# A change to a kernel

A Trainium2 kernel in raw Bass. Each change is traced through the code before it is run; then its result is given, and at the end why.

## The inputs

From the reference program:

~~~python
kernel_name = 'mk_lm_tower_d1_tok_ids1024_r4_a6d61a'
~~~

The reference program's inputs, by name, type and shape:

~~~text
x: int32 [8, 256]
L0_tok_emb: float32 [8000, 256]
L0_tok_pos_emb: float32 [1024, 256]
L0_tok_A_diag: float32 [4, 64]
L0_tok_B: float32 [4, 256, 64]
L0_tok_C: float32 [4, 64, 256]
L0_tok_D: float32 [4, 256, 256]
L0_tok_w1: float32 [4, 256, 1024]
L0_tok_b1: float32 [4, 1024]
L0_tok_w2: float32 [4, 1024, 256]
L0_tok_b2: float32 [4, 256]
L0_tok_ln1_s: float32 [4, 256]
L0_tok_ln1_b: float32 [4, 256]
L0_tok_ln2_s: float32 [4, 256]
L0_tok_ln2_b: float32 [4, 256]
L0_tok_lnf_s: float32 [256]
L0_tok_lnf_b: float32 [256]
L0_attn_Wq: float32 [256, 256]
L0_attn_Wk: float32 [256, 256]
L0_attn_Wv: float32 [256, 256]
L0_attn_Wo: float32 [256, 256]
L0_attn_gamma: float32 [16]
L0_ffn_wqkv: float32 [2, 256, 1536]
L0_ffn_q_scale: float32 [2, 64]
L0_ffn_k_scale: float32 [2, 64]
L0_ffn_wo: float32 [2, 512, 256]
L0_ffn_ln_g: float32 [2, 256]
L0_ffn_ln_b: float32 [2, 256]
L0_ffn_w1: float32 [2, 256, 1364]
L0_ffn_b1: float32 [2, 1364]
L0_ffn_w2: float32 [2, 682, 256]
L0_ffn_b2: float32 [2, 256]
~~~

## The kernel

This version passes the check below. Parts that the changes do not touch are left out, as marked.

~~~python
import concourse.bass as bass
from concourse import mybir
from contextlib import ExitStack
import numpy as np
F32 = mybir.dt.float32
F32R = mybir.dt.float32r
I32 = mybir.dt.int32
U32 = mybir.dt.uint32
ALU = mybir.AluOpType
ACT = mybir.ActivationFunctionType
AX = mybir.AxisListType
ds = bass.ds
P = 128
NT = 16
# ... lines 15 to 18 left out
DC = D // P
# ... lines 20 to 32 left out
def tower_phase(nc, sems, X, dram, raw, wa):
    L, S, F = 4, 64, 1024
    FC = F // P
# ... lines 36 to 40 left out
    with ExitStack() as ctx:
# ... lines 42 to 50 left out
        raw_2 = sb("raw_2", [P, FC, D])
# ... lines 52 to 60 left out
        w2_hi = sb("w2_hi", [P, FC, D], F32R)
        w2_lo = sb("w2_lo", [P, FC, D], F32R)
# ... lines 63 to 127 left out
        def front_parts(eng, l):
# ... lines 129 to 133 left out
            eng.tensor_tensor(b_cat[:, :, S:2 * S], raw_b[:, :, :], b_cat[:, :, 0:S].bitcast(F32), ALU.subtract)
            eng.tensor_tensor(c_cat[:, :], raw_c[:, :], c_top[:, :].bitcast(F32), ALU.subtract)
            eng.tensor_tensor(d_lo[:, :, :], raw_d[:, :, :], d_hi[:, :, :].bitcast(F32), ALU.subtract).then_inc(front_split, 1)
# ... lines 137 to 140 left out
        def sync(sp, early):
            sp.dma_start(ids[:, :], dram["x"].rearrange("s (t p) -> p (s t)", p=P)).then_inc(s_ids, 16)
            for l in range(L):
# ... lines 144 to 158 left out
                sp.dma_start(raw_2[:, :, :], dram["L0_tok_w2"][l].rearrange("(c p) s -> p c s", p=P)).then_inc(raw_w2, 16)
# ... lines 160 to 169 left out
        def tensor(pe, early):
# ... lines 171 to 179 left out
            def state_in(l, g):
# ... lines 181 to 185 left out
                for c in range(DC):
                    pe.matmul(ps_u[:, 0, :], b_cat[:, c, :], nh[0][:, c, :], start=(c == 0), stop=False, skip_group_check=True)
                    mm = pe.matmul(ps_u[0:S, 0, :], b_cat[:, c, 0:S], nl[0][:, c, :], start=False, stop=(c == DC - 1), skip_group_check=True)
# ... lines 189 to 192 left out
            def direct_first():
                for t in range(GT):
# ... lines 195 to 198 left out
                    for i, (a, w) in enumerate(passes):
                        pe.matmul(out, a, w, start=(t % 2 == 0 and i == 0), stop=False, skip_group_check=True)
            def state_first():
                pe.wait_ge(hs_split, 1)
                pe.wait_ge(hs_twin, 1)
                for t in range(GT):
                    tok = slice(t * P, (t + 1) * P)
                    out = ps_t[:, t // 2, (t % 2) * D:(t % 2 + 1) * D]
                    pe.matmul(out, hs_hi[:, tok], c_hi[:, :], start=False, stop=False, skip_group_check=True)
                    mm = pe.matmul(out, hs_cat[:, tok], c_cat[:, :], start=False, stop=(t % 2 == 1), skip_group_check=True)
                mm.then_inc(y_full, 1)
            def state_out(l, g):
# ... lines 211 to 213 left out
                for t in range(GT):
# ... lines 215 to 219 left out
                    for i, (a, w) in enumerate(passes):
                        mm = pe.matmul(out, a, w, start=(t % 2 == 0 and i == 0),
                                       stop=(t % 2 == 1 and i == len(passes) - 1), skip_group_check=True)
# ... lines 223 to 236 left out
            def output(l, g, j):
# ... lines 238 to 243 left out
                for t in range(GT):
                    tok = slice(t * P, (t + 1) * P)
                    out = ps_o[:, t // 2, (t % 2) * D:(t % 2 + 1) * D]
                    pe.matmul(out, g_hi[:, j % 4, tok], w2_hi[:, j, :], start=(j == 0 and t % 2 == 0), stop=False, skip_group_check=True)
                    pe.matmul(out, g_hi[:, j % 4, tok], w2_lo[:, j, :], start=False, stop=False, skip_group_check=True)
                    mm = pe.matmul(out, g_lo[:, j % 4, tok], w2_hi[:, j, :], start=False,
                                   stop=(j == FC - 1 and t % 2 == 1), skip_group_check=True)
# ... lines 251 to 300 left out
        def scalar(act, early):
# ... lines 302 to 310 left out
            def state_hi(l, g):
                act.wait_ge(scanned, num(l, g) + 2)
                act.activation(hs_hi[:, :], hs[:, :], ACT.Copy).then_inc(hs_hi_done, 1)
                act.activation(hs_cat[0:S, :], hs[0:S, :], ACT.Copy).then_inc(hs_twin, 1)
            def gelu(l, g, j):
# ... lines 316 to 321 left out
                act.activation(g_hi[:, j % 4, :], gf[:, j % 2, :], ACT.Copy).then_inc(g_hi_done, 1)
            def take_ln(l, count):
                act.activation(ln_cur[:, :, :], ln_all[:, :, ds(l * DC, DC)], ACT.Copy).then_inc(cur_ready, 1)
                act.wait_ge(cur_ready, count)
            def take_fb(l, count):
                act.activation(fb_cur[:, :], fb_all[:, ds(l * FC, FC)], ACT.Copy).then_inc(cur_ready, 1)
                act.wait_ge(cur_ready, count)
            def w1_hi_part(l, j, used):
# ... lines 330 to 332 left out
                act.activation(w1_hi[:, :, j * P:(j + 1) * P], raw_1[:, :, j * P:(j + 1) * P], ACT.Copy).then_inc(w1_h, 1)
            def w2_hi_part(l, j, used):
# ... lines 335 to 337 left out
                act.activation(w2_hi[:, j, :], raw_2[:, j, :], ACT.Copy).then_inc(w2_h, 1)
            def step(l, g, front, early=None):
# ... lines 340 to 365 left out
                if isinstance(l, int):
                    act.wait_ge(wa_raw, 16 * 7)
                    act.activation(wa_parts[g][0], wa_parts[g][2], ACT.Copy).then_inc(wa_h, 1)
# ... lines 369 to 382 left out
            act.activation(ln_cur[:, :, :], ps_o[:, 0, 0:NLN].rearrange("p (k m) -> p k m", k=4)[:, :, 0:DC], ACT.Copy).then_inc(cur_ready, 1)
            act.activation(ln_all[:, :, :], ps_o[:, 0, 0:NLN].rearrange("p (k m) -> p k m", k=4), ACT.Copy).then_inc(vec_read, 1)
            act.activation(fb_all[:, :], ps_o[:, 0, NLN:NLN + NFB], ACT.Copy).then_inc(vec_read, 1)
# ... lines 386 to 400 left out
        def vector(dve, early):
# ... lines 402 to 418 left out
            def norm(k, l, g):
# ... lines 420 to 422 left out
                for t in range(GT):
                    ins = dve.tensor_scalar(xn[k][:, t, :], X[:, GT * g + t, :], mv[k][:, t, 0:1], rs[k][:, t:t + 1],
                                            ALU.subtract, ALU.mult)
                ins.then_inc(xn_ready[k], 1)
            def spread_lo(k, l, g):
                n = num(l, g)
                for c in range(DC):
                    dve.wait_ge(nf_done[k], n * DC + c + 2)
                    dve.tensor_tensor(nl[k][:, c, :], nf[k][:, c, :], nh[k][:, c, :].bitcast(F32),
                                      ALU.subtract).then_inc(n_split[k], 1)
# ... lines 433 to 436 left out
            def state_lo(l, g):
                n = num(l, g)
                dve.wait_ge(hs_hi_done, n + 1)
                dve.tensor_tensor(hs_cat[S:2 * S, :], hs[0:S, :], hs_hi[0:S, :].bitcast(F32), ALU.subtract).then_inc(hs_split, 1)
# ... lines 441 to 447 left out
            def gelu_lo(l, g, j):
                n = num(l, g) * FC + j
                dve.wait_ge(g_hi_done, n + 1)
                dve.tensor_tensor(g_lo[:, j % 4, :], gf[:, j % 2, :], g_hi[:, j % 4, :].bitcast(F32),
                                  ALU.subtract).then_inc(g_split, 1)
# ... lines 453 to 549 left out
            def spread_first(k):
# ... lines 551 to 556 left out
                for c in range(DC):
                    dve.tensor_tensor(nl[k][:, c, :], nf[k][:, c, :], nh[k][:, c, :].bitcast(F32), ALU.subtract).then_inc(n_split[k], 1)
# ... lines 559 to 587 left out
        def gpsimd(pool, early):
# ... lines 589 to 600 left out
            def w1_lo_part(l, j):
                pool.wait_ge(w1_h, l * FC + j + 1)
                col = slice(j * P, (j + 1) * P)
                pool.tensor_tensor(w1_lo[:, :, col], raw_1[:, :, col], w1_hi[:, :, col].bitcast(F32), ALU.subtract).then_inc(w1_split, 1)
            def w2_lo_part(l, j):
                pool.wait_ge(w2_h, l * FC + j + 1)
                pool.tensor_tensor(w2_lo[:, j, :], raw_2[:, j, :], w2_hi[:, j, :].bitcast(F32), ALU.subtract).then_inc(w2_split, 1)
            def step(l, g, front, ahead):
# ... lines 609 to 629 left out
                if isinstance(l, int):
                    pool.wait_ge(wa_h, g + 1)
                    hi, lo, whole = wa_parts[g]
                    pool.tensor_tensor(lo, whole, hi.bitcast(F32), ALU.subtract).then_inc(wa_l, 1)
# ... lines 634 to 665 left out
        return (sync, tensor, scalar, vector, gpsimd), dict(front=front_split, w1=w1_split, w2=w2_split, wa=wa_l, layers=L, chunks=FC)
def attention_phase(nc, sems, X, dram, wa, out, raw, qkv, tower):
    H, HD = 16, 16
    ROW = 64
# ... lines 670 to 672 left out
    M = NT // 2
    ST = 2
    STOK = ST * P
# ... lines 676 to 682 left out
    with ExitStack() as ctx:
# ... lines 684 to 713 left out
        ps = ctx.enter_context(nc.psum_tensor("a_ps", [P, 8, 512], F32))
# ... lines 715 to 730 left out
        def real(s):
            return 0 <= s < M
# ... lines 733 to 744 left out
        def tensor(pe):
# ... lines 746 to 751 left out
            def project(t, dst, lo, hi, full):
                tok = slice(t * P, (t + 1) * P)
                for c in range(DC):
                    pe.matmul(dst, nh[:, c, tok], w_hi[:, c, lo:hi], start=(c == 0), stop=False)
                    pe.matmul(dst, nh[:, c, tok], w_lo[:, c, lo:hi], start=False, stop=False)
                    mm = pe.matmul(dst, nl[:, c, tok], w_hi[:, c, lo:hi], start=False, stop=(c == DC - 1))
# ... lines 758 to 762 left out
            def first_values():
                for t in range(ST):
                    tok = slice(t * P, (t + 1) * P)
                    dst = ps[:, 1, t * D:(t + 1) * D]
                    cols = slice(2 * D, 3 * D)
                    for c in range(DC):
                        pe.matmul(dst, nh[:, c, tok], w_hi[:, c, cols], start=(t == 0 and c == 0), stop=False, skip_group_check=True)
                        pe.matmul(dst, nh[:, c, tok], w_lo[:, c, cols], start=False, stop=False, skip_group_check=True)
                        mm = pe.matmul(dst, nl[:, c, tok], w_hi[:, c, cols], start=False, stop=(t == ST - 1 and c == DC - 1), skip_group_check=True)
# ... lines 772 to 779 left out
            def distances(s, c, b):
# ... lines 781 to 786 left out
                for x in range(2):
                    rows = slice(ROW * x, ROW * x + ROW)
                    pe.matmul(ps[:, 2 * b + x, 0:2 * P], kt[rows, c, t1:t1 + P], qt[rows, c, t0:t0 + 2 * P], start=True, stop=True)
                for x in range(2):
                    rows = slice(ROW * x, ROW * x + ROW)
                    mm = pe.matmul(ps[:, 2 * b + x, 2 * P:3 * P], kt[rows, c, t0:t0 + P], qt[rows, c, t0:t0 + P], start=True, stop=True)
                mm.then_inc(d_full, 1)
            def values(s, q, b):
# ... lines 795 to 798 left out
                for late in range(2):
                    for j in range(QUAD):
                        h = QUAD * q + j
                        slot = h % SLOTS
                        dst = ps[32 * j:32 * j + 32, 2 * b + q // 2, (q % 2) * STOK:(q % 2 + 1) * STOK]
                        if late:
                            mm = pe.matmul(dst[:, 0:P], v[:, t0, h, :], e[:, slot, 2 * P:3 * P], start=False, stop=True, skip_group_check=True)
                        else:
                            pe.matmul(dst, v[:, t0 + 1, h, :], e[:, slot, 0:2 * P], start=True, stop=False, skip_group_check=True)
                mm.then_inc(pv_done, 1)
            def project_out(s, b):
                pe.wait_ge(ot_split, 2 * s + 2)
                for t in range(ST):
                    dst = ps[:, 2 * b, t * D:(t + 1) * D]
                    tok = slice(t * P, (t + 1) * P)
                    for q in range(HQ):
                        pe.matmul(dst, ot_hi[:, q, tok], wo_hi[:, q, :], start=(t == 0 and q == 0), stop=False, skip_group_check=True)
                        pe.matmul(dst, ot_hi[:, q, tok], wo_lo[:, q, :], start=False, stop=False, skip_group_check=True)
                        mm = pe.matmul(dst, ot_lo[:, q, tok], wo_hi[:, q, :], start=False, stop=(t == ST - 1 and q == HQ - 1), skip_group_check=True)
# ... lines 818 to 959 left out
        def scalar(act):
            def spread(s, b):
# ... lines 962 to 964 left out
                act.activation(nh[:, :, :].rearrange("p c t -> p (c t)"), ps[:, b, :], ACT.Copy).then_inc(nh_done, 1)
# ... lines 966 to 970 left out
            def query_hi(s, t, b):
# ... lines 972 to 975 left out
                act.activation(qs[t][:, :, 0:HD], q, ACT.Copy)
                act.activation(qs[t][:, :, HD:2 * HD], q, ACT.Copy).then_inc(q_hi, 1)
            def key_hi(s, t, b):
# ... lines 979 to 982 left out
                act.activation(ks[t][:, :, 0:HD], k, ACT.Copy, scale=-2.0)
                act.activation(ks[t][:, :, 2 * HD:3 * HD], k, ACT.Copy, scale=-2.0).then_inc(k_hi, 1)
            def keep_values(s, t, b):
# ... lines 986 to 988 left out
                act.activation(v[:, s % 2 * ST + t, :, 0:HD], ps[:, 2 * b, 0:D].rearrange("p (h d) -> p h d", h=H), ACT.Copy).then_inc(v_done, 1)
            def turned_q(s, t, b):
# ... lines 991 to 994 left out
                act.activation(qt[:, :, tok], ps[:, 2 * b:2 * b + 2, :].rearrange("p b (h t) -> p (b h) t", t=P), ACT.Copy).then_inc(qt_done, 1)
            def turned_k(s, t, b):
# ... lines 997 to 1000 left out
                act.activation(kt[:, :, tok], ps[:, 2 * b:2 * b + 2, :].rearrange("p b (h t) -> p (b h) t", t=P), ACT.Copy).then_inc(kt_done[t], 1)
# ... lines 1002 to 1012 left out
            def output_hi(s, k, b):
# ... lines 1014 to 1016 left out
                act.activation(ot_hi[:, 2 * k:2 * k + 2, :].rearrange("p q t -> p (q t)"), ps[:, 2 * b + k, :], ACT.Copy).then_inc(ot_h, 1)
            def qkv_first(k):
                act.wait_ge(s_qkv, 16)
                act.activation(qkv_part(qkv[0], k), qkv_raw(k), ACT.Copy).then_inc(qkv_h, 1)
# ... lines 1021 to 1061 left out
            def first_kept(t):
                act.wait_ge(v_full, 2)
                act.activation(v[:, t, :, 0:HD], ps[:, 1, t * D:(t + 1) * D].rearrange("p (h d) -> p h d", h=H), ACT.Copy).then_inc(v_done, 1)
# ... lines 1065 to 1089 left out
        def vector(dve):
# ... lines 1091 to 1104 left out
            def norm_apply(s, k):
# ... lines 1106 to 1108 left out
                for t in range(ST):
                    ins = dve.tensor_scalar(xn[k][:, t, :], X[:, ST * s + t, :], mv[k][:, t, 0:1], rs[k][:, t:t + 1], ALU.subtract, ALU.mult)
                ins.then_inc(xn_ready[k], 1)
            def split_x(s, b):
                dve.wait_ge(nh_done, s + 1)
                dve.tensor_tensor(nl[:, :, :].rearrange("p c t -> p (c t)"), ps[:, b, :], nh[:, :, :].rearrange("p c t -> p (c t)").bitcast(F32),
                                  ALU.subtract).then_inc(n_split, 1)
# ... lines 1116 to 1120 left out
            def stack(s, t, b):
# ... lines 1122 to 1132 left out
                dve.tensor_tensor(qs[t][:, :, 2 * HD:3 * HD], q, qs[t][:, :, 0:HD].bitcast(F32), ALU.subtract)
                dve.wait_ge(k_hi, n + 1)
                dve.scalar_tensor_tensor(ks[t][:, :, HD:2 * HD], k, -2.0, ks[t][:, :, 0:HD].bitcast(F32), ALU.mult, ALU.subtract).then_inc(qk_read, 1)
                dve.wait_ge(nrm_hi, n + 1)
                dve.tensor_tensor(qs[t][:, :, 3 * HD + 1:3 * HD + 2], nrm[t][:, 0:H].unsqueeze(2),
                                  qs[t][:, :, 3 * HD:3 * HD + 1].bitcast(F32), ALU.subtract)
                dve.tensor_tensor(ks[t][:, :, 3 * HD + 3:3 * HD + 4], nrm[t][:, H:2 * H].unsqueeze(2),
                                  ks[t][:, :, 3 * HD + 2:3 * HD + 3].bitcast(F32), ALU.subtract).then_inc(stacked, 1)
# ... lines 1141 to 1153 left out
            def output_lo(s, k, b):
                dve.wait_ge(ot_h, 2 * s + k + 1)
                dve.tensor_tensor(ot_lo[:, 2 * k:2 * k + 2, :].rearrange("p q t -> p (q t)"), ps[:, 2 * b + k, :],
                                  ot_hi[:, 2 * k:2 * k + 2, :].rearrange("p q t -> p (q t)").bitcast(F32), ALU.subtract).then_inc(ot_split, 1)
# ... lines 1158 to 1215 left out
            def opening(g, k):
                if g == NG - 2:
                    if k == 0:
                        dve.wait_ge(tower["front"], tower["layers"])
                        dve.wait_ge(tower["w1"], tower["layers"] * tower["chunks"])
                        dve.wait_ge(tower["w2"], tower["layers"] * tower["chunks"])
# ... lines 1222 to 1259 left out
        def gpsimd(pool):
# ... lines 1261 to 1278 left out
            def qkv_rest(k):
                pool.wait_ge(qkv_h, k + 1)
                pool.tensor_tensor(qkv_part(qkv[1], k), qkv_raw(k), qkv_part(qkv[0], k).bitcast(F32), ALU.subtract).then_inc(qkv_l, 1)
# ... lines 1282 to 1352 left out
def window_opening(nc, ctx):
    L, H, HD, INNER, HID = 2, HEADS3, HD3, HEADS3 * HD3, 682
    FC = -(-HID // P)
    IC = INNER // P
    ST = 2
    STOK = ST * P
# ... lines 1359 to 1362 left out
    raw_2 = sb("raw_2", [P, FC, D])
# ... lines 1364 to 1384 left out
    return raw_o, raw_2, ln_all, b1_all, b2_all, tab, neghalf, ident, mask, x0_st, x0_mv, x0_ve, x0_rs, xs, ah, al, ss, sc, lg, y0, ya, yb, rn
def window_phase(nc, sems, X, dram, out, raw, qkv, opening, done):
    L, H, HD, INNER, HID = 2, HEADS3, HD3, HEADS3 * HD3, 682
    FC = -(-HID // P)
    HIDP = FC * P
    FULL = (FC - 1) * P
    LAST, UP = HID - FULL, P // 2
    IC = INNER // P
    ST = 2
    STOK = ST * P
    NSQ = NT // ST
    M = L * NSQ
# ... lines 1397 to 1402 left out
    with ExitStack() as ctx:
# ... lines 1404 to 1412 left out
        raw_o, raw_2, ln_all, b1_all, b2_all, tab, neghalf, ident, mask, x0_st, x0_mv, x0_ve, x0_rs, xs, ah, al, ss, sc, lg, y0, ya, yb, rn = opening
        scl = raw_2[:, 0:2, :].rearrange("p c n -> p (c n)").rearrange("p (i u x) -> p i u x", i=2, u=2)
# ... lines 1415 to 1421 left out
        w2_hi = sb("w2_hi", [P, FC, D], F32R)
        w2_lo = sb("w2_lo", [P, FC, D], F32R)
# ... lines 1424 to 1441 left out
        gate = sb("gate", [P, FC, STOK])
        last_a = sb("last_a", [P, STOK])
        nf = gate[:, 0:DC, :]
        HS = 3
        h_hi = sb("h_hi", [P, HS, STOK], F32R)
        h_lo = sb("h_lo", [P, HS, STOK], F32R)
# ... lines 1448 to 1453 left out
        RB = (3, 1, 0, 2)
        names = ("h_out h_in_0 h_in_1 b2_added stored vec ident maskz mask pad padp fill raw_qkv raw_o raw_2 raw_1 hi_qkv hi_o hi_2 hi_1 "
# ... lines 1456 to 1458 left out
                 "moved turner t2_full nf_done split2 g_full gelu_done a_full gated h_hi h_split h_used xb x_out")
        S = {x: sem(x) for x in names.split()}
        def xt(m, t):
            return X[:, ST * (m % NSQ) + t, :]
        def x2(m):
            return X[:, ST * (m % NSQ):ST * (m % NSQ) + ST, :].rearrange("p t d -> p (t d)")
        def real(m):
            return 0 <= m < M
        def by_matmul(m):
            return M - 2 <= m < M
        def two(u):
            return slice(2 * u % SLOTS, 2 * u % SLOTS + 2)
        def half_of(m):
            return slice(m % 2 * STOK, m % 2 * STOK + STOK)
        out_v = out.rearrange("s (t p) d -> p (s t) d", p=P)
        def sync(sp):
            def load_ow(l):
                if l:
                    sp.wait_ge(S["split_o"], 1)
                    sp.wait_ge(S["split_2"], 1)
# ... lines 1479 to 1485 stand in the diff
            def load_1(l):
                if l:
                    sp.wait_ge(S["split_qkv"], 3)
                w1 = dram["L0_ffn_w1"][l].rearrange("(c p) (u n) -> p c u n", p=P, u=2)
                for u in range(2):
                    sp.dma_start(raw_1[:, :, u, 0:FULL], w1[:, :, u, 0:FULL]).then_inc(S["raw_1"], 16)
                for u in range(2):
                    sp.dma_start(raw_1[:, :, 1, FULL + UP * u:FULL + UP * u + LAST], w1[:, :, u, FULL:HID]).then_inc(S["raw_1"], 16)
            def store(f):
                sp.wait_ge(S["x_out"], f + 1)
                q = ST * (f - NSQ)
                sp.dma_start(out_v[:, q:q + ST, :], X[:, q:q + ST, :]).then_inc(S["stored"], 16)
            def load_h(f):
                if f < NSQ + 2:
                    sp.wait_ge(S["split_o"], 2)
                else:
                    sp.wait_ge(S["xb"], f - 1)
                q = ST * (f - NSQ)
# ... lines 1504 to 1511 left out
            def prefetch():
# ... lines 1513 to 1525 left out
                for i in range(L):
                    for u in range(2):
                        b1 = dram["L0_ffn_b1"][i, u * HID:(u + 1) * HID]
                        sp.dma_start(b1_all[:, i, u, 0:FC - 1], b1[0:(FC - 1) * P].rearrange("(c p) -> p c", p=P)).then_inc(S["vec"], 16)
                        for row in range(0, UP * u + 1, UP):
                            sp.dma_start(b1_all[row:row + LAST, i, u, FC - 1:FC], b1[FULL:HID].rearrange("(p c) -> p c", c=1)).then_inc(S["vec"], 16)
# ... lines 1532 to 1577 left out
        def tensor(pe):
# ... lines 1579 to 1605 left out
            def scores(u):
# ... lines 1607 to 1613 left out
                for x in range(2):
                    rows = slice(HD * x, HD * x + HD)
                    pe.matmul(ps_d[:, x, 0:P], qt[rows, c, t0:t1], kt[rows, c, t0:t1], start=True, stop=True)
                for x in range(2):
                    rows = slice(HD * x, HD * x + HD)
                    mm = pe.matmul(ps_d[:, x, P:SC], qt[rows, c, t1:t2], kt[rows, c, t0:t2], start=True, stop=True)
# ... lines 1620 to 1626 left out
            def values(u):
# ... lines 1628 to 1633 left out
                for late in range(2):
                    for x in range(2):
                        slot = (2 * u + x) % PTS
                        vs = slice((2 * c + x) * HD, (2 * c + x + 1) * HD)
                        dst = ps_a[HD * x:HD * x + HD, 0, :]
                        if late:
                            mm = pe.matmul(dst[:, P:2 * P], v[:, t0 + 1, vs], pt[:, slot, 2 * P:3 * P], start=False, stop=True, skip_group_check=True)
                        else:
                            pe.matmul(dst[:, 0:2 * P], v[:, t0, vs], pt[:, slot, 0:2 * P], start=True, stop=False, skip_group_check=True)
                mm.then_inc(S["pv_done"], 1)
            def project_out(o, b):
# ... lines 1645 to 1647 left out
                for t in range(ST):
                    dst = ring[:, RB[b], t * D:(t + 1) * D]
                    tok = slice(o % 2 * STOK + t * P, o % 2 * STOK + (t + 1) * P)
                    for c in range(IC):
                        pe.matmul(dst, ot_hi[:, c, tok], wo_hi[:, c, :], start=(t == 0 and c == 0), stop=False, skip_group_check=True)
                        pe.matmul(dst, ot_hi[:, c, tok], wo_lo[:, c, :], start=False, stop=False, skip_group_check=True)
                        mm = pe.matmul(dst, ot_lo[:, c, tok], wo_hi[:, c, :], start=False, stop=(t == ST - 1 and c == IC - 1), skip_group_check=True)
                mm.then_inc(S["y_full"], 1)
            def shift_rows(o):
                pe.wait_ge(S["turner"], 3)
                pe.wait_ge(S["x_mid"], o + 1)
                pe.wait_ge(S["sm_done"], H * M)
                xg = X[:, ST * (o % NSQ):ST * (o % NSQ) + ST, P:D]
                dst = ps_d[:, o % 2, 0:STOK].rearrange("p (t d) -> p t d", d=P)
                pe.matmul(dst, down[:, :], xg, start=True, stop=False, skip_group_check=True)
                pe.matmul(dst[:, 1, :], carry[:, :], xg[:, 0, :], start=False, stop=True, skip_group_check=True).then_inc(S["moved"], 1)
# ... lines 1664 to 1669 left out
            def hidden_in(f, j, u, b, full):
                if j == 0:
                    pe.wait_ge(S["split2"], f + 1)
                    if f in (0, NSQ):
                        pe.wait_ge(S["split_1"], 2 * (f // NSQ) + 2 - u)
                chunks = (j,) if u == 0 and j == FC - 2 else (j, j + 1)
                for j in chunks:
                    dst = ring[:, RB[b], j % 2 * STOK:(j % 2 + 1) * STOK]
                    cols = slice(j * P, (j + 1) * P)
                    for c in range(DC):
                        pe.matmul(dst, w1_hi[:, c, u, cols], nh[:, c, :], start=(j % 2 == 0 and c == 0), stop=False, skip_group_check=True)
                        pe.matmul(dst, w1_lo[:, c, u, cols], nh[:, c, :], start=False, stop=False, skip_group_check=True)
                        mm = pe.matmul(dst, w1_hi[:, c, u, cols], nl[:, c, :], start=False, stop=(j == chunks[-1] and c == DC - 1), skip_group_check=True)
                mm.then_inc(S[full], 1)
            def hidden_out(f, j, b):
                if j == 0 and f in (0, NSQ):
                    pe.wait_ge(S["split_2"], f // NSQ + 1)
                pe.wait_ge(S["h_split"], FC * f + j + 1)
                for t in range(ST):
# ... lines 1689 to 1696 stand in the diff
                if real(g):
                    if real(c):
                        pe.wait_ge(S["v_done"], 2 * c + 1)
                    pe.wait_ge(S["gelu_done"], FC * g + 2)
                    hidden_in(g, 2, 0, 3, "a_full")
                if real(d):
                    values(NU * d + 0)
                    turn_p(H * d + 3)
                if real(b):
                    pe.wait_ge(S["split1"], b + 1)
                    pe.wait_ge(S["split1"], b + 1)
                    project(b, 0, 0, 0, "q_full")
                if last_output:
                    last_output()
                if real(c):
                    if real(g):
                        pe.wait_ge(S["gated"], FC * g + 4)
                    pe.wait_ge(S["v_done"], 2 * c + 1)
# ... lines 1715 to 1848 left out
                    pe.wait_ge(S["q_read"], 2 * b + 2)
                    project(b, 1, 2, 2, "v_full")
                if real(c):
                    turn_p(H * c + 2)
                if real(b):
                    if real(f):
                        pe.wait_ge(S["gated"], FC * f + 2)
                    pe.wait_ge(S["k_read"], 2 * b + 1)
                    pe.wait_ge(S["kscaled"], 2 * b + 1)
                    turn(0, 1, 1, "ks_full")
            def turn_first():
                pe.wait_ge(S["ident"], 2)
                pe.wait_ge(done["relu"], H * (NSQ - 1) + 4)
                turn_in(0, 0)
            return half, turn_first
        def scalar(act):
            def hi_o(l):
                act.wait_ge(S["raw_o"], 16 * l + 16)
# ... lines 1867 to 1876 stand in the diff
                    act.wait_ge(S["vec"], 16 * NLOAD)
                    act.wait_ge(S["fill"], 1)
                act.wait_ge(S["raw_1"], 64 * l + 64)
                act.wait_ge(S["g_full" if u else "a_full"], NSQ * FC // 2 * l)
                cols = slice(0, FULL + (UP + LAST) * u)
                act.activation(w1_hi[:, :, u, cols], raw_1[:, :, u, cols], ACT.Copy).then_inc(S["hi_1"], 1)
            def hi_qkv(i, full):
                act.wait_ge(S["raw_qkv"], 16)
                act.wait_ge(S[full], 2 * NSQ)
                cols = slice(i * INNER, (i + 1) * INNER)
                act.activation(qkv_hi[:, :, cols], raw_qkv[:, :, cols], ACT.Copy).then_inc(S["hi_qkv"], 1)
            def spread(m, b):
                act.wait_ge(S["t1_full"], m + 1)
                if m:
                    act.wait_ge(S["v_full"], 2 * m)
                act.activation(ah[:, 0, :], ring[:, RB[b], 0:STOK], ACT.Copy)
                act.activation(ah[:, 1, 1:STOK], ring[:, RB[b], STOK:2 * STOK - 1], ACT.Copy).then_inc(S["ah_done"], 1)
            def keep_values(n, t, b):
# ... lines 1895 to 1897 left out
                act.activation(v[:, n % 2 * ST + t, :], ring[:, RB[b], :], ACT.Copy).then_inc(S["v_done"], 1)
# ... lines 1899 to 1910 left out
            def turned(n, t, i, b):
# ... lines 1912 to 1916 left out
                dst = kt if i else qt
                tok = slice(n % 2 * STOK + t * P, n % 2 * STOK + (t + 1) * P)
                act.activation(dst[:, :, tok], ring[:, RB[b], :].rearrange("p (c t) -> p c t", t=P), ACT.Copy).then_inc(S["kt_done" if i else "qt_done"], 1)
            def probabilities(k):
                act.wait_ge(S["sm_done"], k + 1)
                act.activation(pr[:, k % SLOTS, 0:P], pr[:, k % SLOTS, 0:P], ACT.Exp, scale=-1.0,
                               bias=mx[:, k % (2 * H), 0:1], accum_out=rsum[:, k % SLOTS, 0:1])
                act.activation(pr[:, k % SLOTS, P:SC], pr[:, k % SLOTS, P:SC], ACT.Exp, scale=-1.0,
                               bias=mx[:, k % (2 * H), 1:2], accum_out=rsum[:, k % SLOTS, 1:2]).then_inc(S["p_done"], 1)
            def output_hi(u):
                m, c = divmod(u, NU)
                act.wait_ge(S["pv_done"], u + 1)
                if c == 0 and m >= 2:
                    act.wait_ge(S["y_full"], m - 1)
                act.activation(ot_hi[:, c, half_of(m)], ps_a[:, 0, 0:STOK], ACT.Copy).then_inc(S["ot_h"], 1)
            def norm(f):
                act.wait_ge(S["nmr"], f + 1)
                act.wait_ge(S["t2_full"], f)
                for t in range(ST):
                    act.activation(xn[:, t, 0:P], xt(f, t)[:, 0:P], ACT.Identity, bias=nmr[:, t:t + 1], scale=rs[:, t:t + 1])
                    rows = ps_d[:, f % 2, t * P:(t + 1) * P] if by_matmul(f) else xs[:, f % 2, t, :]
                    ins = act.activation(xn[:, t, P:D], rows, ACT.Identity, bias=nmr[:, t:t + 1], scale=rs[:, t:t + 1])
                ins.then_inc(S["xn"], 1)
# ... lines 1940 to 1946 stand in the diff
                    s, b = (ln_all[:, k, l * DC + c:l * DC + c + 1] for k in range(2))
                    act.activation(nf[:, c, :], ring[:, RB[p], c * STOK:(c + 1) * STOK], ACT.Identity, bias=b, scale=s)
                    act.activation(nh[:, c, :], ring[:, RB[p], c * STOK:(c + 1) * STOK], ACT.Identity, bias=b, scale=s).then_inc(S["nf_done"], 1)
            def gelu(f, j, b):
# ... lines 1951 to 1956 stand in the diff
                    act.activation(gate[0:LAST, j, :], ring[UP:UP + LAST, RB[b], STOK:2 * STOK], ACT.Gelu,
                                   bias=b1_all[UP:UP + LAST, l, 1, j:j + 1]).then_inc(S["gelu_done"], 1)
                    return
                act.activation(gate[:, j, :], ring[:, RB[b], j % 2 * STOK:(j % 2 + 1) * STOK], ACT.Gelu,
                               bias=b1_all[:, f // NSQ, 1, j:j + 1]).then_inc(S["gelu_done"], 1)
            def hidden_hi(f, j):
# ... lines 1963 to 1969 stand in the diff
                    hidden_hi(g, 1)
                if real(d):
                    output_hi(NU * d + 0)
                if h == 5:
                    hi_1(0, 1)
                if real(b):
                    squares(b, 0, 0, 0)
                if real(g):
                    hidden_hi(g, 2)
                if real(d):
                    probabilities(H * d + 6)
                if real(b):
                    squares(b, 0, 1, 1)
                if real(d):
                    probabilities(H * d + 7)
                if real(c):
                    turned(c, 1, 0, 3)
                if real(d):
# ... lines 1988 to 2065 left out
        def vector(dve):
# ... lines 2067 to 2079 left out
            def x0_norm(g):
# ... lines 2081 to 2085 left out
                for t in range(GT):
                    xg = X[:, GT * g + t, :]
                    ins = dve.tensor_scalar(xg, xg, x0_mv[:, t, 0:1], x0_rs[:, t:t + 1], ALU.subtract, ALU.mult)
                ins.then_inc(S["x0"], 1)
            def split_in(m, b):
                dve.wait_ge(S["ah_done"], m + 1)
                dve.tensor_tensor(al[:, 0, :], ring[:, RB[b], 0:STOK], ah[:, 0, :].bitcast(F32), ALU.subtract)
                dve.tensor_tensor(al[:, 1, 1:STOK], ring[:, RB[b], STOK:2 * STOK - 1], ah[:, 1, 1:STOK].bitcast(F32), ALU.subtract).then_inc(S["split1"], 1)
            def rotate(n, t, i, b):
# ... lines 2095 to 2106 left out
                dst = m2[:, i, :].rearrange("p (h u d) -> p h u d", u=2, d=HD // 2)
                dve.wait_ge(S[f"ss_{i}"], 2 * n + t + 1)
                for u in range(2):
                    ins = dve.tensor_tensor(dst[:, :, u, :], src4[:, :, 1 - u, :], sn[:, u, :].unsqueeze(1).broadcast_to([P, H, HD // 2]), ALU.mult)
# ... lines 2111 to 2146 left out
            def output_lo(u):
                m, c = divmod(u, NU)
                dve.wait_ge(S["ot_h"], u + 1)
                dve.tensor_tensor(ot_lo[:, c, half_of(m)], ps_a[:, 0, 0:STOK], ot_hi[:, c, half_of(m)].bitcast(F32), ALU.subtract).then_inc(S["ot_split"], 1)
# ... lines 2151 to 2158 left out
            def norm_stats(f):
                if by_matmul(f):
                    dve.wait_ge(S["moved"], f - (M - 2) + 1)
                else:
                    dve.wait_ge(S[f"shifted_{f % 2}"], 32 * (f // 2 + 1))
                for t in range(ST):
                    rows = ps_d[:, f % 2, t * P:(t + 1) * P] if by_matmul(f) else xs[:, f % 2, t, :]
                    ins = dve.bn_stats(st[:, f % 2, t, 1, :], rows)
# ... lines 2167 to 2173 left out
                dve.wait_ge(S["mv"], f + 1)
                if f:
                    dve.wait_ge(S["rs"], f)
                dve.tensor_scalar(ve[:, :], mv[:, :, 1], EPS, None, ALU.add).then_inc(S["ve"], 1)
            def norm_shift(f):
                dve.wait_ge(S["rs"], f + 1)
                if f:
                    dve.wait_ge(S["xn"], f)
                dve.scalar_tensor_tensor(nmr[:, :], mv[:, :, 0], -1.0, rs[:, :], ALU.mult, ALU.mult).then_inc(S["nmr"], 1)
            def split_normed(f):
                dve.wait_ge(S["nf_done"], DC * f + DC)
                dve.tensor_tensor(nl[:, :, :], nf, nh[:, :, :].bitcast(F32), ALU.subtract).then_inc(S["split2"], 1)
            def gated(f, j, b):
                dve.wait_ge(S["gelu_done"], FC * f + j + 1)
                if j == FC - 1:
                    dve.tensor_tensor(gate[0:LAST, j, :], last_a[0:LAST, :], gate[0:LAST, j, :], ALU.mult).then_inc(S["gated"], 1)
                    return
                dve.wait_ge(S["a_full"], FC // 2 * f + j // 2 + 1)
                dve.scalar_tensor_tensor(gate[:, j, :], ring[:, RB[b], j % 2 * STOK:(j % 2 + 1) * STOK], b1_all[:, f // NSQ, 0, j:j + 1], gate[:, j, :],
# ... lines 2193 to 2198 stand in the diff
                dve.wait_ge(S["h_used"], FC * f + FC)
                dve.tensor_tensor(x2(f), ring[:, RB[b], :], x2(f), ALU.add).then_inc(S["x_out"], 1)
            def half(h):
                a, b, c, d, e, f, g = h, h - 1, h - 2, h - 3, h - 4, h - 5, h - 6
                if real(f):
                    norm_shift(f)
                if real(b):
                    clamp(b, 0)
                if g == M - 1:
                    hidden_lo(g, 1)
                    hidden_lo(g, 2)
                if real(g):
                    gated(g, 4, 3 if real(d) else 0)
                    gated(g, 5, 3 if real(d) else 0)
                if g == M - 1:
                    hidden_lo(g, 3)
                    hidden_lo(g, 4)
                    hidden_lo(g, 5)
                if real(b):
                    rotate(b, 1, 0, 2)
                if real(c):
                    soft(H * c + 0)
                    soft(H * c + 1)
                if real(b):
                    rotate(b, 1, 1, 3)
                if real(f):
                    split_normed(f)
                if real(e):
                    add_attention(e, 0)
                if real(c):
                    soft(H * c + 2)
                if real(d):
                    turned_p(H * d + 6)
# ... lines 2232 to 2237 stand in the diff
                if real(c):
                    soft(H * c + 4)
                    soft(H * c + 5)
                    inverse_sums(NU * c + 1)
                    turned_p(H * c + 0)
                if real(g):
                    add_output(g, 1)
                if real(b):
                    clamp(b, 1)
                if real(c):
                    turned_p(H * c + 1)
                if real(b):
                    inverse_root(b, 0)
                if real(e):
                    norm_stats(e)
                if real(f):
                    gated(f, 0, 1)
                    gated(f, 1, 1)
# ... lines 2256 to 2278 left out
                if real(f):
                    if f == M - 1:
                        hidden_lo(f, 0)
# ... lines 2282 to 2312 left out
            def fills():
                dve.wait_ge(done["y_full"], NSQ)
                for w in (w1_hi, w1_lo):
                    dve.memset(w[:, :, 1, FULL + UP + LAST:HIDP].bitcast(F32), 0.0)
                dve.memset(gate[:, FC - 1, :], 0.0)
                for w in (w2_hi, w2_lo):
# ... lines 2319 to 2322 left out
        def gpsimd(pool):
# ... lines 2324 to 2326 left out
            def lo_o(l):
                pool.wait_ge(S["hi_o"], l + 1)
                pool.tensor_tensor(wo_lo[:, :, :], raw_o[:, :, :], wo_hi[:, :, :].bitcast(F32), ALU.subtract).then_inc(S["split_o"], 1)
            def lo_2(l):
                pool.wait_ge(S["hi_2"], l + 1)
                pool.tensor_tensor(w2_lo[0:LAST, FC - 1, :], raw_2[0:LAST, FC - 1, :], w2_hi[0:LAST, FC - 1, :].bitcast(F32), ALU.subtract)
                pool.tensor_tensor(w2_lo[:, 0:FC - 1, :], raw_2[:, 0:FC - 1, :], w2_hi[:, 0:FC - 1, :].bitcast(F32), ALU.subtract).then_inc(S["split_2"], 1)
            def lo_1(l, u):
                pool.wait_ge(S["hi_1"], 2 * l + (1 if u else 2))
                cols = slice(0, FULL + (UP + LAST) * u)
                pool.tensor_tensor(w1_lo[:, :, u, cols], raw_1[:, :, u, cols], w1_hi[:, :, u, cols].bitcast(F32), ALU.subtract).then_inc(S["split_1"], 1)
            def lo_qkv(i):
                pool.wait_ge(S["hi_qkv"], i + 1)
                cols = slice(i * INNER, (i + 1) * INNER)
                pool.tensor_tensor(qkv_lo[:, :, cols], raw_qkv[:, :, cols], qkv_hi[:, :, cols].bitcast(F32), ALU.subtract).then_inc(S["split_qkv"], 1)
            def add_sin(n, t, i):
                pool.wait_ge(S["k_read" if i else "q_read"], 2 * n + t + 1)
                pool.tensor_tensor(m1[:, t, i, :], m1[:, t, i, :], m2[:, i, :], ALU.add).then_inc(S[f"rota_{i}"], 1)
            def scale_k(n, t):
                pool.wait_ge(S["rota_1"], 2 * n + t + 1)
                pool.wait_ge(S["rn_done"], 2 * n + t + 1)
                mk = m1[:, t, 1, :].rearrange("p (h d) -> p h d", d=HD)
                pool.tensor_tensor(mk, mk, rn[:, n % 2, t, 1, :].unsqueeze(2).broadcast_to([P, H, HD]), ALU.mult).then_inc(S["kscaled"], 1)
            def scale_p(u):
                pool.wait_ge(S["ri"], u + 1)
                s = two(u)
                pool.tensor_tensor(pr[:, s, 0:P], pr[:, s, 0:P], rinv[:, s, 0:1].broadcast_to([P, 2, P]), ALU.mult)
                pool.tensor_tensor(pr[:, s, P:SC], pr[:, s, P:SC], rinv[:, s, 1:2].broadcast_to([P, 2, SC - P]), ALU.mult).then_inc(S["scaled"], 1)
            def hidden_lo(f, j):
                pool.wait_ge(S["h_hi"], FC * f + j + 1)
                pool.tensor_tensor(h_lo[:, j % HS, :], gate[:, j, :], h_hi[:, j % HS, :].bitcast(F32), ALU.subtract).then_inc(S["h_split"], 1)
            def rstd(f):
                pool.wait_ge(S["ve"], f + 1)
                if f:
                    pool.wait_ge(S["xn"], f)
                pool.tensor_tensor(rs[:, :], ve[:, :], neghalf[:, 0:ST], ALU.pow).then_inc(S["rs"], 1)
            def add_bias(f):
                l = f // NSQ
                pool.wait_ge(S["xn"], f + 1)
                xg = X[:, ST * (f % NSQ):ST * (f % NSQ) + ST, :]
                b2 = b2_all[:, l * D:(l + 1) * D].unsqueeze(1).broadcast_to([P, ST, D])
                if l == 0:
                    pool.tensor_tensor(xg, xg, b2, ALU.add).then_inc(S["xb"], 1)
                else:
                    pool.tensor_tensor(xg, xg, b2, ALU.add).then_inc(S["b2_added"], 1)
                    pool.wait_ge(S[f"h_in_{f % 2}"], 16 * ((f - NSQ) // 2 + 1))
                    pool.wait_ge(S["b2_added"], f - NSQ + 1)
                    pool.tensor_tensor(x2(f), x2(f), hres[:, f % 2, :], ALU.add).then_inc(S["xb"], 1)
            def row_matrices():
                pool.wait_ge(S["rota_0"], 2 * M)
                pool.wait_ge(S["rota_1"], 2 * M)
# ... lines 2378 to 2382 left out
            def half(h):
# ... lines 2384 to 2392 left out
                if 0 <= f < M - 1:
                    hidden_lo(f, 0)
                if h == 5:
                    lo_2(0)
                if h == M + 1:
                    row_matrices()
                if 0 <= f < M - 1:
                    hidden_lo(f, 1)
                if h == 3:
                    x0_root(3)
                if h == 8:
                    lo_qkv(2)
                if real(c):
                    scale_p(NU * c + 2)
                if 0 <= f < M - 1:
                    hidden_lo(f, 2)
                if h == 0:
                    x0_root(1)
                if h == 4:
                    lo_1(0, 1)
                if real(a):
                    add_sin(a, 0, 0)
                    add_sin(a, 0, 1)
                if h == 7:
                    lo_qkv(0)
# ... lines 2418 to 2424 stand in the diff
                    lo_1(1, 0)
                if real(e):
                    add_bias(e)
                if h == 7:
                    lo_qkv(1)
                if real(a):
                    add_sin(a, 1, 0)
                if h == 4:
                    lo_1(0, 0)
                if h == 10:
                    lo_o(1)
                if real(b):
                    scale_p(NU * b + 0)
                    scale_p(NU * b + 1)
                if real(a):
                    scale_k(a, 0)
                if h == 11:
                    lo_1(1, 1)
# ... lines 2443 to 2460 left out
def program(nc, dram, out):
    with ExitStack() as ctx:
# ... lines 2463 to 2466 left out
        with ExitStack() as first:
# ... lines 2468 to 2472 left out
            with nc.Block() as block:
# ... lines 2474 to 2477 left out
                def _(pe):
                    _, opening, _ = a_tensor(pe)
# ... lines 2480 to 2580 left out
~~~

## The check

Each version is built for the chip and then run in the instruction-level simulator with its race detector on. The run must end, and the outputs must be finite and agree with the reference within bounds. A version can fail by a data race, a semaphore race, a deadlock, NaN or inf, wrong values, a read of memory that it has not written, or a refusal by the build. The simulator fills memory that was never written with NaN and refuses most reads of bytes that still belong to an earlier tile.

## Change 1, to the kernel above

~~~diff
--- before.py
+++ after.py
@@ -1479,7 +1479,8 @@
                 sp.dma_start(raw_o[:, :, :], dram["L0_ffn_wo"][l].rearrange("(c p) n -> p c n", p=P)).then_inc(S["raw_o"], 16)
                 w2 = dram["L0_ffn_w2"][l]
                 sp.dma_start(raw_2[:, 0:FC - 1, :], w2[0:(FC - 1) * P, :].rearrange("(c p) n -> p c n", p=P)).then_inc(S["raw_2"], 16)
-                sp.dma_start(raw_2[0:LAST, FC - 1, :], w2[(FC - 1) * P:HID, :]).then_inc(S["raw_2"], 16)
+                for row in (0, UP):
+                    sp.dma_start(raw_2[row:row + LAST, FC - 1, :], w2[(FC - 1) * P:HID, :]).then_inc(S["raw_2"], 16)
             def load_qkv():
                 sp.wait_ge(S["split_1"], 2)
                 sp.dma_start(raw_qkv, dram["L0_ffn_wqkv"][1].rearrange("(c p) n -> p c n", p=P)).then_inc(S["raw_qkv"], 16)
@@ -1689,8 +1690,10 @@
                     tok = slice(t * P, (t + 1) * P)
                     dst = ring[:, RB[b], t * D:(t + 1) * D]
                     pe.matmul(dst, h_hi[:, j % HS, tok], w2_hi[:, j, :], start=(j == 0 and t == 0), stop=False, skip_group_check=True)
-                    pe.matmul(dst, h_hi[:, j % HS, tok], w2_lo[:, j, :], start=False, stop=False, skip_group_check=True)
-                    mm = pe.matmul(dst, h_lo[:, j % HS, tok], w2_hi[:, j, :], start=False, stop=(j == FC - 1 and t == ST - 1), skip_group_check=True)
+                    mm = pe.matmul(dst, h_hi[:, j % HS, tok], w2_lo[:, j, :], start=False, stop=(j == FC - 1 and t == ST - 1), skip_group_check=True)
+                    if j == FC - 1:
+                        continue
+                    mm = pe.matmul(dst, h_lo[:, j % HS, tok], w2_hi[:, j, :], start=False, stop=False, skip_group_check=True)
                 mm.then_inc(S["h_used"], 1)
             def half(h, last_output=None):
                 a, b, c, d, e, f, g = h, h - 1, h - 2, h - 3, h - 4, h - 5, h - 6
@@ -1867,10 +1870,11 @@
                 act.wait_ge(S["y_full"], NSQ * l)
                 act.activation(wo_hi[:, :, :], raw_o[:, :, :], ACT.Copy).then_inc(S["hi_o"], 1)
             def hi_2(l):
-                act.wait_ge(S["raw_2"], 32 * l + 32)
+                act.wait_ge(S["raw_2"], 48 * l + 48)
                 act.wait_ge(S["h_used"], NSQ * FC * l)
                 act.wait_ge(S["fill"], 1)
-                act.activation(w2_hi[0:LAST, FC - 1, :], raw_2[0:LAST, FC - 1, :], ACT.Copy)
+                for row in (0, UP):
+                    act.activation(w2_hi[row:row + LAST, FC - 1, :], raw_2[row:row + LAST, FC - 1, :], ACT.Copy)
                 act.activation(w2_hi[:, 0:FC - 1, :], raw_2[:, 0:FC - 1, :], ACT.Copy).then_inc(S["hi_2"], 1)
             def hi_1(l, u):
                 if l == 0 and u:
@@ -1940,7 +1944,7 @@
             def affine(f, p):
                 act.wait_ge(S["t2_full"], f + 1)
                 if f >= 1:
-                    act.wait_ge(S["h_split"], FC * f)
+                    act.wait_ge(S["h_split"], FC * f - FC + DC)
                     act.wait_ge(S["a_full"], FC // 2 * f)
                 l = f // NSQ
                 for c in range(DC):
@@ -1951,6 +1955,8 @@
                 act.wait_ge(S["g_full"], FC // 2 * f + j // 2 + 1)
                 if j < DC:
                     act.wait_ge(S["split2"], f + 1)
+                if f and j == DC:
+                    act.wait_ge(S["h_split"], FC * f)
                 if j == FC - 1:
                     l = f // NSQ
                     act.activation(last_a[0:LAST, :], ring[0:LAST, RB[b], STOK:2 * STOK], ACT.Identity, bias=b1_all[0:LAST, l, 0, j:j + 1])
@@ -1963,7 +1969,8 @@
                 act.wait_ge(S["gated"], FC * f + j + 1)
                 if FC * f + j >= HS:
                     act.wait_ge(S["h_used"], FC * f + j - HS + 1)
-                act.activation(h_hi[:, j % HS, :], gate[:, j, :], ACT.Copy).then_inc(S["h_hi"], 1)
+                rows = LAST if j == FC - 1 else P
+                act.activation(h_hi[0:rows, j % HS, :], gate[0:rows, j, :], ACT.Copy).then_inc(S["h_hi"], 1)
             def half(h):
                 a, b, c, d, e, f, g = h, h - 1, h - 2, h - 3, h - 4, h - 5, h - 6
                 if real(g):
@@ -2193,6 +2200,10 @@
                                          ALU.add, ALU.mult).then_inc(S["gated"], 1)
             def hidden_lo(f, j):
                 dve.wait_ge(S["h_hi"], FC * f + j + 1)
+                if j == FC - 1:
+                    dve.wait_ge(S["h_split"], FC * f + j)
+                    dve.tensor_tensor(h_hi[UP:UP + LAST, j % HS, :], gate[0:LAST, j, :], h_hi[0:LAST, j % HS, :].bitcast(F32), ALU.subtract).then_inc(S["h_split"], 1)
+                    return
                 dve.tensor_tensor(h_lo[:, j % HS, :], gate[:, j, :], h_hi[:, j % HS, :].bitcast(F32), ALU.subtract).then_inc(S["h_split"], 1)
             def add_output(f, b):
                 dve.wait_ge(S["xb"], f + 1)
@@ -2232,6 +2243,8 @@
                 if real(c):
                     inverse_sums(NU * c + 0)
                     soft(H * c + 3)
+                if 0 <= g < M - 1:
+                    hidden_lo(g, 5)
                 if real(d):
                     output_lo(NU * d + 2)
                     turned_p(H * d + 7)
@@ -2418,7 +2431,6 @@
                 if 0 <= f < M - 1:
                     hidden_lo(f, 3)
                     hidden_lo(f, 4)
-                    hidden_lo(f, 5)
                 if real(c):
                     scale_p(NU * c + 3)
                 if h == 12:
~~~

### Trace

1. Hunks in order. Constants: HID=682, FC=6, FULL=640, LAST=42, UP=64, HS=3, NSQ=8, M=16; DC=2 (STOK·DC=512 fills one ring bank).
- load_ow: the last w2 chunk is loaded twice, into `raw_2[0:42,5]` and `raw_2[64:106,5]`; `raw_2` gets 48 per layer.
- hidden_out: for j=5 the `h_lo` matmul is dropped; `stop` and the `h_used` increment move to the `w2_lo` matmul.
- hi_2: waits `48*l+48`; copies rows 0:42 and 64:106 into `w2_hi[:,5]`.
- affine: the `h_split` wait becomes `6f-4`.
- gelu: new wait `h_split >= 6f` at j=2.
- hidden_hi: j=5 writes only rows 0:42 of `h_hi` slot 2.
- DVE hidden_lo: j=5 waits `h_split >= 6f+5` and writes `h_hi[64:106, 2]`.
- DVE half: `hidden_lo(g,5)` added for g<15.
- Pool half: `hidden_lo(f,5)` removed.

2. `raw_2` count. Three DMAs of 16 give 48 after layer 0 and 96 after layer 1, matching the waits 48 and 96. Layer 1's loads sit behind `sp.wait_ge(S["split_2"], 1)`, which follows hi_2(0), so 48 is met only by layer 0's three. The two copies go to disjoint partitions. Closed.

3. hi_2 copy at partitions 64:106: start 64 is a quadrant start, the dtype pair equals that of the row-0 copy. Ordering against the memset in `fills` is `act.wait_ge(S["fill"], 1)`; against layer 0's matmuls, `h_used >= 48*l`. In chunk 5, lo_2 writes only `w2_lo[0:LAST, 5]`. The body of `for w in (w2_hi, w2_lo):` in `fills` is left out, so which rows are zeroed is not printed.

4. What PE reads at j=5: `h_hi[:, 2, tok]`, all 128 rows, against `w2_hi[:,5]` and `w2_lo[:,5]`. Slot 2 is shared by j=2 and j=5. Who wrote each row? Rows 0:42 come from hidden_hi(f,5), rows 64:106 from DVE hidden_lo(f,5), rows 42:64 and 106:128 from hidden_hi(f,2), which writes `0:P`. So all rows are written and finite from f=0 on. The stale rows meet w2 rows that neither hi_2 nor lo_2 writes. The earlier version also contracted over 128 rows, so those weight rows had to be finite; whether they are exactly zero rests on the unprinted memset, since before the change `gate[:, FC-1]` being zeroed would have masked any finite value. With zeros there: product 1 = hi·w_hi + lo·w_hi, product 2 = hi·w_lo + lo·0, the same three terms as before.

5. New DVE instruction, legality. Inputs `gate[0:42,5]` and `h_hi[0:42,2]` both start at partition 0, so the rule on two SBUF inputs in different quadrants (the Trainium skill, "VectorE: DVE Perf Modes") is not triggered; only the output starts at 64. The output is an F32R tile as `h_lo` was. The output spans 42 partitions from 64, aligned to a quadrant start.

6. Write-after-read on `h_hi[64:106, 2]`. Earlier accessors: ACT write hidden_hi(f,2), Pool read hidden_lo(f,2), PE read hidden_out(f,2). DVE waits `h_hi >= 6f+6`, that is hidden_hi(f,5), which waited `h_used >= 6f+3`, so PE's j=2 matmuls are done; those waited `h_split >= 6f+3`, covering Pool's read and ACT's write. Next writer hidden_hi(f+1,2) waits `h_used >= 6(f+1)+2-2 = 6f+6`, PE's j=5, which followed `h_split >= 6f+6`. Both directions are ordered.

7. `h_split` now has two producers within a trip (f < 15); can a wait be met by the wrong increment? For f=0: Pool gives 1..5. DVE waits ≥5, gives 6. Could Pool's (1,0) supply the 6th instead? It waits `h_hi >= 7`, hidden_hi(1,0), which waits `gated >= 7` (DVE) and `h_used >= 4`. On DVE, hidden_lo(0,5) is in half h=6 (g=0) after `soft(H*c+3)`, and `gated(f,0,1)` with f=h-5=1 comes later in the same half. So gated(1,0) is issued after hidden_lo(0,5) on the in-order DVE queue (ScalarE/VectorE queues are strict FIFO per the Trainium skill, "PSUM — Partial Sum Buffer"). That alone is issue order, so an explicit chain is sought: gated(1,0) → hidden_hi(1,0) → Pool. ACT's order prints `hidden_hi(g,1)`, `hidden_hi(g,2)` early in a half; the position of hidden_hi(f,0) is left out. The new wait `h_split >= 6f` in gelu(f,2) precedes it if gelu(1,2) is issued earlier; gated(f,0), gated(f,1) are late in the half, and PE waits `gelu_done >= FC*g+2` before the next `hidden_in(g,2,0)`, so that order cannot be fixed from the printed lines. Between the two DVE instructions lie many dependent DVE operations and waits, and both increments are completion increments of one FIFO engine. No early increment is shown.

8. Middle trip f=7: Pool 43..47, DVE waits 47, gives 48; PE j=5 waits 48. Last: f=14 Pool 85..89, DVE 90 in half h=20. f=15: DVE hidden_lo(15,0) is at f==M-1 in the tail of half h=20, after the new call, giving 91; then 92..95, the wait `>= 95` is met by DVE's own (15,4), giving 96. Totals are unchanged.

9. affine's weakened wait. It writes `nf = gate[:,0:2]` and `nh`. Earlier readers of gate[0:2]: hidden_lo(f-1,0) and (f-1,1), counts 6(f-1)+2 = 6f-4, exactly the new wait; hidden_hi reads precede them through `h_hi`. `nh` is guarded by `a_full >= 3f`. Closed by the count.

10. gate[2..5] rewritten by gelu(f,j≥2): readers hidden_lo(f-1,2..5), covered by `h_split >= 6f` at j=2; later j follow on ACT. `last_a` is read by gated(f-1,5), before hidden_hi(f-1,5), before h_split 6f. Covered too.

11. Deadlock? DVE hidden_lo(g,5) in half h needs hidden_hi(g,5) and Pool's (g,4). The Pool's naming of f is left out; it uses `add_sin(a)`, `scale_k(a)` where DVE uses b, so its half is offset by one and its f is DVE's g. Pool issues hidden_lo(f,3),(f,4) after `add_sin(a,0,1)`, and before `scale_p(NU*c+3)`, `add_bias`, `add_sin(a,1,0)`. hidden_hi(g,5) needs gated(g,5), earlier in DVE's half, and `h_used >= 6g+3`. Does ACT or PE, before those points, need a DVE instruction placed after the new call (`output_lo(NU*d+2)`, `turned_p(H*d+7)`)? ACT lines 1988–2065 and PE lines 1715–1848 are left out. One sign of design: `split_normed(f)` precedes the call and needs affine(f); the old wait `h_split >= 6f` would have cycled there, and the hunk removes it. gelu(f,2) waits on hidden_lo(f-1,5), which comes before gated(f,0) in DVE order, so no cycle forms through gelu. For g=15 `add_output(g,1)` follows as before.

12. PSUM flags: `start` is unchanged; `stop` only moves to the last matmul issued, and `h_used` is attached to that matmul for j=5, t=1. Matmuls complete in order, so one increment per j remains.

13. Weighing. No printed line shows a certain fault. Open possibilities, in order: a cycle through the new DVE wait in unprinted ACT/PE orders (step 11), the two-producer `h_split` (step 7), nonzero padding in w2 (step 4). The riskiest new access is the DVE write to `h_hi[UP:UP + LAST, j % HS, :]`, closed by `dve.wait_ge(S["h_hi"], FC * f + j + 1)` with `act.wait_ge(S["h_used"], FC * f + j - HS + 1)`. The forecast is a pass.

Verdict before the run: it passes the check (chance of passing: 62 in 100).

### Result

The version passed the check. It also gave the right result on a Trainium2 chip.

## Why change 1 passed

A near version failed with a data race:

~~~text
RaceCondition: Serialization hazard (Pool instruction with Q7 core 4 writing SBUF partitions 64-79 then Pool instruction with Q7 core 0 writing SBUF partitions 64-79): the earlier instruction is Pool instruction #400 and engine Pool is only synchronized with Pool instructions through #397 when the current instruction issues; two Q7 cores both reading, or both writing, the same 16 SBUF partitions at the same time can corrupt data and hang the Pool engine (seen on trn2 hardware). Make the Pool engine wait for the earlier instruction's completion before it issues the current one.
Earlier instruction:
[cut]
~~~

From that version to this one:

~~~diff
--- before.py
+++ after.py
@@ -1945,5 +1945,5 @@
                 act.wait_ge(S["t2_full"], f + 1)
                 if f >= 1:
-                    act.wait_ge(S["h_split"], FC * f)
+                    act.wait_ge(S["h_split"], FC * f - FC + DC)
                     act.wait_ge(S["a_full"], FC // 2 * f)
                 l = f // NSQ
@@ -1956,4 +1956,6 @@
                 if j < DC:
                     act.wait_ge(S["split2"], f + 1)
+                if f and j == DC:
+                    act.wait_ge(S["h_split"], FC * f)
                 if j == FC - 1:
                     l = f // NSQ
@@ -2200,4 +2202,5 @@
                 dve.wait_ge(S["h_hi"], FC * f + j + 1)
                 if j == FC - 1:
+                    dve.wait_ge(S["h_split"], FC * f + j)
                     dve.tensor_tensor(h_hi[UP:UP + LAST, j % HS, :], gate[0:LAST, j, :], h_hi[0:LAST, j % HS, :].bitcast(F32), ALU.subtract).then_inc(S["h_split"], 1)
                     return
@@ -2241,4 +2244,6 @@
                     inverse_sums(NU * c + 0)
                     soft(H * c + 3)
+                if 0 <= g < M - 1:
+                    hidden_lo(g, 5)
                 if real(d):
                     output_lo(NU * d + 2)
@@ -2363,7 +2368,4 @@
             def hidden_lo(f, j):
                 pool.wait_ge(S["h_hi"], FC * f + j + 1)
-                if j == FC - 1:
-                    pool.tensor_tensor(h_hi[UP:UP + LAST, j % HS, :], gate[0:LAST, j, :], h_hi[0:LAST, j % HS, :].bitcast(F32), ALU.subtract).then_inc(S["h_split"], 1)
-                    return
                 pool.tensor_tensor(h_lo[:, j % HS, :], gate[:, j, :], h_hi[:, j % HS, :].bitcast(F32), ALU.subtract).then_inc(S["h_split"], 1)
             def rstd(f):
@@ -2430,5 +2432,4 @@
                     hidden_lo(f, 3)
                     hidden_lo(f, 4)
-                    hidden_lo(f, 5)
                 if real(c):
                     scale_p(NU * c + 3)
~~~

The most exposed instruction is the new j=5 split. It reads `gate[0:LAST, j, :]` and `h_hi[0:LAST, ...]` and writes `h_hi[UP:UP + LAST, j % HS, :]`, so its output starts at partition 64 and its inputs at 0.

The near version also issued it on Pool, straight after `hidden_lo(f, 4)`. The message gives the rule: two Q7 cores must not both write the same 16 partitions at once. Cores are counted from the start partition, which fits core 0 writing 64-79. A start-0 write such as `h_lo[:, j % HS, :]` reaches 64-79 through core 4, and is likely the earlier instruction. Pool's only wait there was `pool.wait_ge(S["h_hi"], ...)`, an ACT signal. The Trainium skill, "GPSIMD Engine Reference", states that consecutive Pool instructions are no barrier between cores. The hazard is real on trn2.

This version removes the Pool branch and calls `hidden_lo(g, 5)` on VectorE. The Pool calls of `hidden_lo` that remain start every operand at partition 0. `dve.wait_ge(S["h_split"], FC * f + j)` puts VectorE's increment after Pool's five per trip. The relaxed wait 6f-4 still covers the readers of `gate[:, 0:DC, :]`, and `h_split >= FC * f` in gelu covers chunks 2 to 5. The near version lacked the VectorE wait and the one in gelu (its wait in affine was the stronger `FC * f`) but failed on the Pool hazard, and no run shown has the VectorE call for every trip without these two waits, so their need is not tested.

The trace in hindsight. Steps 5 to 10 decided it: the write sits on VectorE, `h_hi` and `h_used` order it, and the counts 47, 48, 90 and 96 recount correctly. The trace never asked why the instruction left Pool, so it did not name the hazard of an output at partition 64 with start-0 neighbours. Step 9 took `a_full` to cover `nh`, but the `g_full` matmuls of `hidden_in` read `nh` too, so that cover rests on the left-out PE order. Step 4 rested on the left-out memset, step 7 on issue order and left-out ACT lines, and step 11 on left-out ACT and PE orders and a guessed Pool offset. The pass settles these in the simulator: no hang, no race on `h_split`, and padding that leaves the result within bounds. The chip run also gave the right result.

To carry over. When a change adds a Pool instruction whose operand starts at a partition other than 0, count the Q7 cores from that start and check for a wait on the previous Pool instruction's completion. When such an instruction moves to another engine, recount every wait on the semaphore that now has two producers.
